# A change to a kernel

A Trainium2 kernel in raw Bass. Each change is traced through the code before it is run; then its result is given, and at the end why.

## The inputs

The reference program's inputs, by name, type and shape:

~~~text
x: float32 [12500, 64]
src: int32 [200000]
dst: int32 [200000]
edge_attr_32: float32 [200000, 32]
edge_weight: float32 [200000]
edge_weight_n2: float32 [200000]
L0_gnn_Wf1: float32 [160, 64]
L0_gnn_bf1: float32 [64]
L0_gnn_Ws1: float32 [160, 64]
L0_gnn_bs1: float32 [64]
L0_gnn_gw1: float32 [64]
L0_gnn_gb1: float32 [64]
L0_gnn_gm1: float32 [64]
L0_gnn_Wf2: float32 [160, 64]
L0_gnn_bf2: float32 [64]
L0_gnn_Ws2: float32 [160, 64]
L0_gnn_bs2: float32 [64]
L0_gnn_gw2: float32 [64]
L0_gnn_gb2: float32 [64]
L0_gnn_gm2: float32 [64]
L1_gnn_W: float32 [64, 64]
L1_gnn_b: float32 [64]
L1_gnn_deg_coeff: float32 [2]
L1_gnn_coeff_param: float32 [3]
L1_gnn_scale_param: float32 [1]
~~~

## The kernel

This version passes the check below. Parts that the changes do not touch are left out, as marked.

~~~python
from contextlib import ExitStack
import numpy as np
import concourse.bass as bass
from concourse import mybir
P = 128
N, E, D, DA = 12500, 200000, 64, 32
TILES = 4
COLS = TILES * P
NT = -(-N // P)
NP = NT * P
GROUPS = 2 * (-(-E // (4 * COLS)))
PAIRS = GROUPS // 2
HALF = GROUPS * COLS
EP = 2 * HALF
SLOTS = 2 * TILES
CH = 7
CHUNKS = NT // CH
CP = CHUNKS // 2
CW = CH * D
SEARCH = 448
SC_COLS = 5
S_COLS = 100
SEARCHES = S_COLS // (2 * SC_COLS)
ACCS = 4
RUNS = SLOTS // ACCS
AROWS = NP + P
PADS_FROM = (N - (P - 1) * NT) * D
ZW = AROWS // P * D // 2
ZI = 49 * D
CLEARS = 2 * ACCS + 1 + EP // P * D // ZI
GATE_MIN = -44.0
EPS = 1e-5
SIM_EPS = 1e-8
SLOPE = 0.01
assert NT % (2 * CH) == 0 and SEARCH * SEARCH == EP and NT + 1 <= S_COLS and N > (P - 1) * NT
ALU = mybir.AluOpType
ACT = mybir.ActivationFunctionType
AX = mybir.AxisListType
F32 = mybir.dt.float32
I32 = mybir.dt.int32
BF16 = mybir.dt.bfloat16
ds = bass.ds
class Steps:
    def __init__(self, engine, sem):
        self.engine, self.sem, self.total, self.k, self.at = engine, sem, 0, 0, 0
    def begin(self, trip=0, per=0):
        self.at, self.k = self.total + trip * per, 0
    def end(self, trips=1, per=None):
        assert per is None or per == self.k, (per, self.k)
        self.total += trips * self.k
        self.at, self.k = self.total, 0
    def then(self, instruction):
        self.k += 1
        instruction.then_inc(self.sem, 1)
        self.engine.wait_ge(self.sem, self.at + self.k)
def gnn(nc, x, dst_rows, dst_blocks, dst_prev, block_last, seam_dst, src_g, src_e, dst_e, adj_e, deg_e,
        attr_t, conv, W, b, deg_coeff, coeff_param, scale_param, out):
    with ExitStack() as ctx:
        def sb(name, shape, dt=F32):
            return ctx.enter_context(nc.sbuf_tensor(name, shape, dt))
        def psum(name, shape):
            return ctx.enter_context(nc.psum_tensor(name, shape, F32))
        def sem(name):
            return ctx.enter_context(nc.semaphore(name))
        def two(name):
            return [sem(f"{name}_{i}") for i in range(2)]
        def dram(name, shape, dt=F32):
            return nc.dram_tensor(name, shape, dt).ap()
        inj_d = dram("first_edge_rows", [EP + P, D])
        sums_d = dram("running_sums", [EP + 1, D])
# ... lines 71 to 75 left out
        sums_groups = sums_d[0:EP].rearrange("(g p r) f -> g p (r f)", p=P, r=SLOTS)
        same_groups = same_d.rearrange("(g c) -> g c", c=COLS)
        ident = sb("ident", [P, P])
        ones = sb("ones", [P, P])
        before = sb("before", [P, P])
        zeros = sb("zeros", [P, ZW])
        node_id_i = sb("node_id_i", [P, S_COLS], I32)
        node_id = sb("node_id", [P, S_COLS])
        drop_i = sb("drop_i", [P, 2], I32)
        drop = sb("drop", [P, 2])
        w_dst = sb("w_dst", [P, 2, 2, P])
        w_src = sb("w_src", [P, 2, 2, P])
        w_attr = sb("w_attr", [2 * DA + 1, 2, 2, P])
        norm_w = sb("norm_w", [P, 2, 3, D])
# ... lines 90 to 93 left out
        first_idx = sb("first_idx", [P, NT])
# ... lines 95 to 97 left out
        H = sb("H", [P, NT * D])
        X = sb("X", [P, NT * D])
        put_nodes = sb("put_nodes", [P, 2, CH], I32)
        get_nodes = sb("get_nodes", [P, 2, CH], I32)
        stage = sb("stage", [P, 2, CW])
# ... lines 103 to 116 left out
        G = sb("G", [P, 2, SLOTS * D])
        xd_t = sb("xd_t", [P, 2, COLS])
        arena = sb("arena", [P, 17600])
        def carve():
            at = [0]
            def tile(*shape, dt=F32):
                n = int(np.prod(shape))
                view = arena[:, at[0]:at[0] + n]
                at[0] += n
                if dt != F32:
                    view = view.bitcast(dt)
                names = "abc"[:len(shape)]
                sizes = dict(zip(names[1:], shape[1:]))
                return view.rearrange(f"p ({' '.join(names)}) -> p {' '.join(names)}", **sizes) if len(shape) > 1 else view
            return tile
        tile = carve()
        dst_now, dst_was, src_i, dst_i = (tile(GROUPS * SLOTS, dt=I32) for _ in range(4))
        deg, deg_tmp = tile(GROUPS * SLOTS), tile(GROUPS * SLOTS)
        last_i, last_f, junk = tile(SEARCH, dt=I32), tile(SEARCH), tile(SEARCH)
        block_rows = tile(2, SC_COLS, SEARCH, dt=I32)
        search = tile(2, 3, SC_COLS)
        block_of, first, valid = tile(S_COLS), tile(S_COLS), tile(NT)
        same_all = sb("same_all", [P, EP // P], BF16)
        block_idx = sb("block_idx", [P, 2, SC_COLS], I32)
        tile = carve()
        squares = tile(NT * D)
        xs_t = tile(2, COLS)
        gv = tile(2, 2, COLS)
        soft, msg = tile(COLS), tile(COLS)
        sum_t = tile(2, COLS)
# ... lines 147 to 163 left out
        s_nodes = sem("x_loaded")
        s_search = sem("search_inputs_loaded")
        s_edges = sem("edge_scalars_loaded")
        s_weights = sem("weights_loaded")
        s_zeros = sem("zeros_set")
        s_tiles = sem("weight_tiles_zeroed")
        s_pool = sem("pool_constants")
        s_cleared = sem("tables_cleared")
        s_same_set = sem("same_set")
        s_same = sem("same_stored")
        s_dve = sem("dve_steps")
        s_act = sem("act_steps")
        s_ptick = sem("pool_waited")
        s_atick = sem("act_waited")
        s_petick = sem("pe_waited")
        s_bidx = sem("block_idx_ready")
        s_rows = two("block_rows_gathered")
        s_deg = sem("deg_ready")
        s_dega = sem("deg_activated")
        s_setup = sem("setup_done")
        s_pnodes = sem("put_nodes_ready")
        s_stage = sem("stage_ready")
        s_scat = sem("node_columns_scattered")
        s_table = two("chunk_stored")
# ... lines 188 to 245 left out
        by_sp = [s_table, s_out_st, s_stored]
        def done(rnd, h, buf, back=0):
            return h * 2 + (rnd * GROUPS + buf + 3 - back)
        def cdone(rnd, h, buf, back=0):
            return h * 2 + (rnd * CHUNKS + buf + 3 - back)
        def scattered(rnd, h, buf, column=CH):
            return h * (32 * CH) + 16 * (rnd * NT + buf * CH + column)
        def tabled(rnd, h, back=0):
            return h * 16 + 16 * (rnd * CP + 2 - back)
        def stored(rnd, h, back=0):
            return h * 16 + 16 * (rnd * PAIRS + 2 - back)
        def loaded(layer, h):
            return h * 48 + 48 * (layer * PAIRS + 1)
        def loaded_one(amount, layer, h):
            return h * amount + amount * (layer * PAIRS + 1)
        def gathered(layer, h):
            return h * (16 * SLOTS) + 16 * SLOTS * (layer * PAIRS + 1)
        def added(h, buf, run):
            return h * (16 * SLOTS) + 16 * (buf * SLOTS + run * ACCS) // 2
        def put_before(engine, h, buf):
            for half in range(2):
                if not at_start(h):
                    engine.wait_ge(s_added[half], added(h, buf, 0) - 8 * SLOTS)
        def at_start(h):
            return isinstance(h, int) and h == 0
        def all_trips(engine, body, trips):
            body(0)
            with engine.Fori(1, trips) as i:
                body(i)
        def chunk(h, buf):
            return ds(h * (2 * CW) + buf * CW, CW)
        def ccols(h, buf):
            return ds(h * (2 * CH) + buf * CH, CH)
        def nodes(ap):
            return ap.rearrange("(p t) f -> p (t f)", p=P)
        def by_node(ap):
            return ap.rearrange("p (c f) -> p c f", f=D)
        def across(ap, n):
            return ap.unsqueeze(1).to_broadcast([P, n, ap.shape[1]])
        def along(ap, n):
            return ap.unsqueeze(2).to_broadcast([P, ap.shape[1], n])
        def turned(ap, j):
            return ap.rearrange("p (q j) -> p q j", j=TILES)[:, :, j]
        def pipeline(engine, *stages, steps=None, per=0):
            def step(i, buf):
                for stage_, lag in stages:
                    h = i + (buf - lag) // 2
                    if not isinstance(h, int) or 0 <= h < PAIRS:
                        stage_(h, (buf - lag) % 2)
            lags = [lag for _, lag in stages]
            head, tail = max(1, -(-max(lags) // 2)), PAIRS - -(min(lags) // 2)
            if steps:
                steps.begin()
            for k in range(2 * head):
                step(k // 2, k % 2)
            if steps:
                steps.end()
            with engine.Fori(head, tail) as i:
                if steps:
                    steps.begin(i - head, per)
                step(i, 0)
                step(i, 1)
            if steps:
                steps.end(tail - head, per)
                steps.begin()
            for k in range(2 * tail, GROUPS + max(lags)):
                step(k // 2, k % 2)
            if steps:
                steps.end()
        block = ctx.enter_context(nc.Block())
        @block.sync
        def _(sp):
            def load(out_, in_, s):
                sp.dma_start(out_, in_).then_inc(s, 16)
# ... lines 320 to 348 left out
            for layer in range(3):
                sp.wait_ge(s_scat, 16 * NT * (layer + 1))
                sp.wait_ge(s_sget, 16 * (layer + 1))
                load(inj_d[1:2, :], seam_get[0:1, :], s_sput)
                sp.wait_ge(s_sput, 16 * (layer + 1))
                def load_idx(h, buf):
                    if not at_start(h):
                        if layer < 2:
                            sp.wait_ge(s_gath[buf], gathered(layer, h - 1))
                        else:
                            sp.wait_ge(s_used, done(0, h, buf, 2))
                    load(idx[:, buf], src_g[:, ds((h * 2 + buf) * SLOTS, SLOTS)], s_idx[buf])
                def load_group(h, buf):
                    g = h * 2 + buf
                    sp.wait_ge(s_scan, done(layer, h, buf, 2))
                    load(inj[:, buf], inj_groups[ds(g, 1)].rearrange("a p c -> p (a c)"), s_load[buf])
                    load_same(same, s_load, g, buf)
                    if layer < 2:
                        sp.wait_ge(s_gates, done(layer, h, buf, 2))
                        load(attr[0:2 * DA, buf], attr_t[ds(g, 1)].rearrange("a k c -> k (a c)"), s_attr[buf])
                def load_same(tile_, s, g, buf):
                    for half in range(2):
                        load(tile_[half * D:(half + 1) * D, buf],
                             same_groups[ds(g + half * GROUPS, 1), :].to_broadcast([D, COLS]), s[buf])
                def load_again(h, buf):
                    sp.wait_ge(s_sumt, done(layer, h, buf, 2))
                    load_same(same_sum, s_same_sum, h * 2 + buf, buf)
                def store_sums(h, buf):
                    g = h * 2 + buf
                    sp.wait_ge(s_sums, done(layer, h, buf))
                    load(sums_groups[ds(g, 1)].rearrange("a p c -> p (a c)"), sums[:, buf], s_stored[buf])
# ... lines 380 to 387 left out
                for buf in range(2):
                    sp.wait_ge(s_stored[buf], stored(layer, PAIRS - 1))
                load(seam_row[:], sums_d[EP - 2:EP - 1, :].to_broadcast([P, D]), s_seam)
                table_out = nodes((h_d, wh_d)[layer])
                with sp.Fori(0, CP) as i:
                    for buf in range(2):
                        sp.wait_ge(s_stage, cdone(layer + 1, i, buf))
                        load(table_out[:, chunk(i, buf)], stage[:, buf], s_table[buf])
                if layer == 0:
                    sp.wait_ge(s_hcopy, cdone(0, CP - 1, 1))
                    load(H[P - 1:P, PADS_FROM:NT * D], zeros[0:1, 0:NT * D - PADS_FROM], s_pads)
            for half in range(2):
                sp.wait_ge(s_added[half], 8 * GROUPS * SLOTS)
            with sp.Fori(0, CP) as i:
                for buf in range(2):
                    sp.wait_ge(s_fused, cdone(0, i, buf, 2))
                    for a in range(ACCS):
                        load(fin[:, buf, a], nodes(acc_d[a][0:NP])[:, chunk(i, buf)], s_fin[buf])
                for buf in range(2):
                    sp.wait_ge(s_result, cdone(0, i, buf))
                    load(nodes(out)[:, chunk(i, buf)], z[:, buf], s_out_st[buf])
            for buf in range(2):
                sp.wait_ge(s_out_st[buf], 16 * (CP + 1))
        @block.gpsimd
        def _(pool):
            pool.memset(ident[:], 0.0).then_inc(s_pool, 1)
            pool.memset(before[:], 1.0).then_inc(s_pool, 1)
            pool.wait_ge(s_pool, 2)
            pool.affine_select(out=ident[:], in_=ident[:], compare_op=ALU.not_equal, fill=1.0, base=0,
                               pattern=[[-1, P]], channel_multiplier=1).then_inc(s_pool, 1)
            pool.affine_select(out=before[:], in_=before[:], compare_op=ALU.is_gt, fill=0.0, base=0,
                               pattern=[[-1, P]], channel_multiplier=1).then_inc(s_pool, 1)
            pool.iota(node_id_i[:], pattern=[[1, S_COLS]], base=0, channel_multiplier=NT).then_inc(s_pool, 1)
            pool.iota(drop_i[:, 0:1], pattern=[[1, 1]], base=EP, channel_multiplier=1).then_inc(s_pool, 1)
            pool.iota(drop_i[:, 1:2], pattern=[[1, 1]], base=NP, channel_multiplier=1).then_inc(s_pool, 1)
            def wait(s, value):
                pool.wait_ge(s, value)
                pool.sem_inc(s_ptick, 1)
            def gather(out_, table_in, index, s):
                pool.indirect_dma_start(out_, None, table_in, bass.IndirectOffsetOnAxis(ap=index, axis=0)).then_inc(s, 16)
            with pool.Fori(0, SEARCHES) as i:
                for buf in range(2):
                    wait(s_bidx, cdone(0, i, buf))
                    for c in range(SC_COLS):
                        gather(block_rows[:, buf, c], dst_blocks, block_idx[:, buf, c:c + 1], s_rows[buf])
            for layer in range(3):
                if layer == 0:
                    pool.wait_ge(s_cleared, 16 * CLEARS)
                def put_rows(h):
                    for buf in range(2):
                        wait(s_pnodes, cdone(layer, h, buf))
                        wait(s_stage, cdone(layer, h, buf))
                        for c in range(CH):
                            if layer or buf or c or not at_start(h):
                                wait(s_scat, scattered(layer, h, buf, c))
                            pool.indirect_dma_start(
                                inj_d, bass.IndirectOffsetOnAxis(ap=put_nodes[:, buf, c:c + 1], axis=0),
                                stage[:, buf, c * D:(c + 1) * D], None).then_inc(s_scat, 16)
                all_trips(pool, put_rows, CP)
                table_in = (x, h_d, wh_d)[layer]
                if layer:
                    for buf in range(2):
                        pool.wait_ge(s_table[buf], tabled(layer - 1, CP - 1))
                else:
                    pool.wait_ge(s_edges, 16 * 8)
                if layer:
                    pool.wait_ge(s_sput, 16 * layer)
                gather(seam_get[:], table_in, seam_idx[:], s_sget)
                def gather_group(h, buf, first=0, to=SLOTS):
                    if first == 0:
                        wait(s_idx[buf], h * 16 + 16 * (layer * PAIRS + 1))
                        if layer < 2:
                            wait(s_gt, done(layer, h, buf, 2))
                        else:
                            wait(s_used, done(0, h, buf, 2))
                    for k in range(first, to):
                        gather(G[:, buf, k * D:(k + 1) * D], table_in, idx[:, buf, k:k + 1], s_gath[buf])
                def add_run(h, buf, run):
                    if run == 0:
                        wait(s_pidx, done(0, h, buf))
                        wait(s_put, done(0, h, buf))
                    for a in range(ACCS):
                        half = a // (ACCS // 2)
                        if a % (ACCS // 2) == 0 and (run or buf or not at_start(h)):
                            wait(s_added[half], added(h, buf, run))
                        k = run * ACCS + a
                        pool.indirect_dma_start(
                            acc_d[a], bass.IndirectOffsetOnAxis(ap=put_idx[:, buf, k:k + 1], axis=0),
                            put[:, buf, k * D:(k + 1) * D], None, compute_op=ALU.add).then_inc(s_added[half], 16)
                if layer == 2:
                    split = SLOTS - ACCS // 2
                    pipeline(pool, (lambda h, buf: gather_group(h, buf, 0, split), 0),
                             (lambda h, buf: add_run(h, buf, 0), 2),
                             (lambda h, buf: gather_group(h, buf, split, SLOTS), 0),
                             (lambda h, buf: add_run(h, buf, 1), 2))
                    break
                with pool.Fori(0, PAIRS) as i:
                    for buf in range(2):
                        gather_group(i, buf)
                for buf in range(2):
                    pool.wait_ge(s_stored[buf], stored(layer, PAIRS - 1))
                with pool.Fori(0, CP) as i:
                    for buf in range(2):
                        wait(s_gnodes, cdone(layer, i, buf))
                        for c in range(CH):
                            gather(agg[:, buf, c * D:(c + 1) * D], sums_d, get_nodes[:, buf, c:c + 1], s_agg[buf])
        @block.tensor
        def _(pe):
            pe.wait_ge(s_pool, 7)
            pe.wait_ge(s_weights, 16 * (2 * 19 + 2))
            def turn_inj(layer, h, buf):
                pe.wait_ge(s_load[buf], loaded(layer, h))
                pe.wait_ge(s_scan, done(layer, h, buf, 1))
                for j in range(TILES):
                    mm = pe.transpose(turned(ps_inj, j), inj[:, buf, j * P:(j + 1) * P], ident[:])
                mm.then_inc(s_injt, 1)
            for layer in range(2):
                def turn_rows(h, buf):
                    turn_inj(layer, h, buf)
                    pe.wait_ge(s_gath[buf], gathered(layer, h))
                    pe.wait_ge(s_xs, done(layer, h, buf, 1))
                    for j in range(TILES):
                        mm = pe.transpose(turned(ps_g, j), G[:, buf, j * P:(j + 1) * P], ident[:])
                    mm.then_inc(s_gt, 1)
# ... lines 512 to 523 left out
                def turn_sums(h, buf):
                    pe.wait_ge(s_sumt, done(layer, h, buf))
                    pe.wait_ge(s_sums, done(layer, h, buf, 1))
                    for j in range(TILES):
                        mm = pe.transpose(ps_out[:, j * P:(j + 1) * P], turned(sum_t[:, buf], j), ident[:])
                    mm.then_inc(s_turned, 1)
# ... lines 530 to 534 left out
            with pe.Fori(0, CP) as i:
                for buf in range(2):
                    pe.wait_ge(s_z, cdone(0, i, buf))
                    pe.wait_ge(s_ztc, cdone(0, i, buf, 1))
                    pe.sem_inc(s_petick, 1)
                    for c in range(CH):
                        mm = pe.transpose(ps_gv[0:D, 0, c // TILES, c % TILES * P:(c % TILES + 1) * P],
                                          z[:, buf, c * D:(c + 1) * D], ident[:])
                    mm.then_inc(s_zt, 1)
                    pe.wait_ge(s_ztc, cdone(0, i, buf))
                    pe.wait_ge(s_whc, cdone(0, i, buf, 1))
                    for c in range(CH):
                        mm = pe.matmul(ps_out[:, c * D:(c + 1) * D], x2_t[:, buf, c * P:(c + 1) * P], w_lin[:],
# ... lines 548 to 550 left out
            def turn_src_dst(h, buf):
                turn_inj(2, h, buf)
                pe.wait_ge(s_srcf, done(0, h, buf))
                pe.wait_ge(s_equal, done(0, h, buf, 2))
                for k in range(SLOTS):
                    mm = pe.transpose(spread[:, buf, k], src_f[:, buf, k:k + 1].to_broadcast([P, P]), ident[:])
                mm.then_inc(s_srcb, 1)
                pe.wait_ge(s_scan, done(2, h, buf))
                pe.wait_ge(s_sq, done(0, h, buf, 1))
                for j in range(TILES):
                    mm = pe.transpose(ps_g[:, j * P:(j + 1) * P], turned(xd_t[:, buf], j), ident[:])
                mm.then_inc(s_wt, 1)
            def combine(h, buf):
                pe.wait_ge(s_equal, done(0, h, buf))
                pe.wait_ge(s_wm, done(0, h, buf))
                pe.wait_ge(s_put, done(0, h, buf, 1))
                for k in range(SLOTS):
                    mm = pe.matmul(ps_out[:, k * D:(k + 1) * D], equal[:, buf, k * P:(k + 1) * P],
                                   w_msg[:, buf, k * D:(k + 1) * D], start=True, stop=True)
                mm.then_inc(s_comb, 1)
            pipeline(pe, (turn_src_dst, 0), (combine, 1))
        @block.scalar
        def _(act):
            steps = Steps(act, s_act)
            act.wait_ge(s_zeros, 1)
            for a in range(ACCS):
                rows_a = acc_d[a].rearrange("(p r) f -> p (r f)", p=P)
                for k in range(2):
                    act.dma_start(rows_a[:, k * ZW:(k + 1) * ZW], zeros[:]).then_inc(s_cleared, 16)
            act.dma_start(sums_d[EP:EP + 1, :], zeros[0:1, 0:D]).then_inc(s_cleared, 16)
            inj_rows = inj_d[0:EP].rearrange("(p r) f -> p (r f)", p=P)
            with act.Fori(0, EP // P * D // ZI) as i:
                act.dma_start(inj_rows[:, ds(i * ZI, ZI)], zeros[:, 0:ZI]).then_inc(s_cleared, 16)
            def wait(s, value):
                act.wait_ge(s, value)
                act.sem_inc(s_atick, 1)
            act.wait_ge(s_deg, 1)
            steps.begin()
            steps.then(nc.scalar.activation(deg_tmp, deg_tmp, ACT.Exp))
# ... lines 590 to 594 left out
            for layer in range(2):
                def copy_rows(h, buf):
                    act.wait_ge(s_gt, done(layer, h, buf))
                    act.wait_ge(s_gates, done(layer, h, buf, 2))
                    nc.scalar.copy(xs_t[:, buf], ps_g[:]).then_inc(s_xs, 1)
                def gates(h, buf):
                    act.wait_ge(s_gates, done(layer, h, buf))
                    act.wait_ge(s_msg, done(layer, h, buf, 2))
                    steps.then(nc.scalar.activation(gv[:, buf, 1], ps_gv[:, buf, 1], ACT.Abs))
                    act.wait_ge(s_fold, done(layer, h, buf))
                    both = gv[:, buf].rearrange("p k c -> p (k c)")
                    steps.then(nc.scalar.activation(both, both, ACT.Exp, scale=-1.0))
                    steps.then(nc.scalar.activation(both, both, ACT.Ln, bias=1.0))
                    nc.scalar.activation(both[:, 0:COLS], both[:, 0:COLS], ACT.Exp, scale=-1.0).then_inc(s_lns, 1)
                def copy_sums(h, buf):
                    act.wait_ge(s_turned, done(layer, h, buf))
                    act.wait_ge(s_stored[buf], stored(layer, h, 1))
                    nc.scalar.copy(sums[:, buf], ps_out[:]).then_inc(s_sums, 1)
# ... lines 613 to 616 left out
                if layer == 0:
                    with act.Fori(0, CP) as i:
                        for buf in range(2):
                            wait(s_stage, cdone(1, i, buf))
                            nc.scalar.copy(H[:, chunk(i, buf)], stage[:, buf]).then_inc(s_hcopy, 1)
                    continue
                with act.Fori(0, CP) as i:
                    for buf in range(2):
                        act.wait_ge(s_lnv, cdone(0, i, buf))
                        nc.scalar.activation(small[:, buf, 2], small[:, buf, 2], ACT.Sqrt).then_inc(s_lnr, 1)
                        wait(s_z, cdone(0, i, buf))
                        nc.scalar.copy(H[:, chunk(i, buf)], z[:, buf]).then_inc(s_hcopy, 1)
                        act.wait_ge(s_zt, cdone(0, i, buf))
                        act.wait_ge(s_wh, cdone(0, i, buf, 2))
                        for k, n in ((0, TILES * P), (1, (CH - TILES) * P)):
                            c = nc.scalar.copy(x2_t[0:D, buf, k * COLS:k * COLS + n], ps_gv[0:D, 0, k, 0:n])
                        c.then_inc(s_ztc, 1)
                        act.wait_ge(s_wh, cdone(0, i, buf))
                        act.wait_ge(s_scat, scattered(2, i, buf - 2))
                        act.wait_ge(s_table[buf], tabled(1, i, 1))
                        nc.scalar.copy(stage[:, buf], ps_out[:, 0:CW]).then_inc(s_stage, 1)
                        nc.scalar.copy(X[:, chunk(i, buf)], ps_out[:, 0:CW]).then_inc(s_whc, 1)
            def dst_rows(h, buf):
                act.wait_ge(s_wt, done(0, h, buf))
                act.wait_ge(s_wm, done(0, h, buf, 2))
                nc.scalar.copy(wc[:, buf], ps_g[:]).then_inc(s_wc, 1)
                act.wait_ge(s_n2, done(0, h, buf, 1))
                nc.scalar.activation(sq[:, 0:SLOTS * D], ps_g[:], ACT.Square)
            def copy_put(h, buf):
                act.wait_ge(s_comb, done(0, h, buf))
                put_before(act, h, buf)
                nc.scalar.copy(put[:, buf], ps_out[:]).then_inc(s_put, 1)
            def src_squares(h, buf):
                act.wait_ge(s_gath[buf], gathered(2, h))
                nc.scalar.activation(sq[:, SLOTS * D:], G[:, buf], ACT.Square).then_inc(s_sq, 1)
                act.wait_ge(s_n2, done(0, h, buf))
                nc.scalar.activation(dots[:, 3], dots[:, 3], ACT.Sqrt).then_inc(s_nn, 1)
            pipeline(act, (dst_rows, 0), (copy_put, 1), (src_squares, 0))
            with act.Fori(0, CP) as i:
                for buf in range(2):
                    act.wait_ge(s_lnv, cdone(1, i, buf))
                    nc.scalar.activation(small[:, buf, 2], small[:, buf, 2], ACT.Sqrt).then_inc(s_lnr, 1)
        @block.vector
        def _(dve):
            v = nc.vector
            steps = Steps(dve, s_dve)
            then = steps.then
            v.memset(zeros[:], 0.0).then_inc(s_zeros, 1)
            for s in by_two:
                dve.sem_inc(s, 2)
# ... lines 667 to 678 left out
            v.tensor_tensor(same_all[:], dst_now, dst_was, ALU.is_equal).then_inc(s_same_set, 1)
            then(v.tensor_copy(last_f, last_i))
            dve.wait_ge(s_pool, 7)
            then(v.tensor_copy(node_id[:], node_id_i[:]))
            then(v.tensor_copy(drop[:], drop_i[:]))
            steps.end()
            def find_block(h, buf):
                at = ds(h * (2 * SC_COLS) + buf * SC_COLS, SC_COLS)
                then(v.tensor_scalar(search[:, buf, 0], node_id[:, at], 0.0, None, ALU.add))
                for c in range(SC_COLS):
                    then(v.tensor_scalar(junk, last_f, search[:, buf, 0, c:c + 1], 0.0, ALU.is_lt, ALU.add,
                                         accum_out=search[:, buf, 1, c:c + 1]))
                then(v.tensor_scalar(search[:, buf, 2], search[:, buf, 1], float(SEARCH - 1), None, ALU.min))
                v.tensor_scalar(block_idx[:, buf], search[:, buf, 2], 0.0, None, ALU.add).then_inc(s_bidx, 1)
            def find_edge(h, buf):
                dve.wait_ge(s_rows[buf], h * (16 * SC_COLS) + 16 * SC_COLS)
                for c in range(SC_COLS):
                    then(v.tensor_scalar(junk, block_rows[:, buf, c], search[:, buf, 0, c:c + 1], 0.0, ALU.is_lt,
                                         ALU.add, accum_out=search[:, buf, 1, c:c + 1]))
                then(v.scalar_tensor_tensor(first[:, ds(h * (2 * SC_COLS) + buf * SC_COLS, SC_COLS)], search[:, buf, 2],
                                            float(SEARCH), search[:, buf, 1], ALU.mult, ALU.add))
            def lagged(now, later, trips, per):
                steps.begin()
                now(0, 0)
                steps.end()
                with dve.Fori(0, trips - 1) as i:
                    steps.begin(i, per)
                    now(i, 1)
                    later(i, 0)
                    now(i + 1, 0)
                    later(i, 1)
                steps.end(trips - 1, per)
                steps.begin()
                now(trips - 1, 1)
                later(trips - 1, 0)
                later(trips - 1, 1)
                steps.end()
            lagged(find_block, find_edge, SEARCHES, 26)
            steps.begin()
            f, e = first[:, 0:NT], first[:, 1:NT + 1]
            then(v.tensor_tensor(valid, e, f, ALU.is_gt))
            then(v.scalar_tensor_tensor(valid, node_id[:, 0:NT], float(N), valid, ALU.is_lt, ALU.mult))
            row = squares[:, 0:NT]
            then(v.tensor_scalar(row, f, float(HALF), float(EP - 1), ALU.is_ge, ALU.mult))
            then(v.scalar_tensor_tensor(row, f, 2.0, row, ALU.mult, ALU.subtract))
            then(v.scalar_tensor_tensor(first_idx[:], row, drop[:, 0:1], valid, ALU.subtract, ALU.mult))
            then(v.tensor_scalar(first_idx[:], first_idx[:], drop[:, 0:1], None, ALU.add))
            then(v.tensor_scalar(row, e, float(HALF), float(EP - 1), ALU.is_gt, ALU.mult))
            then(v.scalar_tensor_tensor(row, e, 2.0, row, ALU.mult, ALU.subtract))
            then(v.scalar_tensor_tensor(last_idx[:], row, float(EP + 2), valid, ALU.subtract, ALU.mult))
            then(v.tensor_scalar(last_idx[:], last_idx[:], float(EP), None, ALU.add))
            then(v.tensor_scalar(seam[:], f, float(HALF), None, ALU.is_lt))
            then(v.scalar_tensor_tensor(seam[:], e, float(HALF), seam[:], ALU.is_gt, ALU.mult))
            dve.wait_ge(s_edges, 16 * 8)
            then(v.tensor_scalar(deg, deg, coef_in[:, 0:1], coef_in[:, 1:2], ALU.mult, ALU.add))
            then(v.scalar_tensor_tensor(deg_tmp, deg, -1.0, deg, ALU.mult, ALU.min))
            then(v.tensor_reduce(coef[:, 4:5], coef_in[:, 2:5], AX.X, ALU.max))
            then(v.tensor_scalar(coef[:, 0:3], coef_in[:, 2:5], coef[:, 4:5], None, ALU.subtract))
            v.scalar_tensor_tensor(coef[:, 3:4], coef_in[:, 5:6], -1.0, coef_in[:, 5:6], ALU.mult,
                                   ALU.min).then_inc(s_deg, 1)
            steps.end()
            dve.wait_ge(s_nodes, 32)
            def stage_idx(rnd, h, buf):
                if rnd or not at_start(h):
                    dve.wait_ge(s_scat, scattered(rnd, h, buf - 2))
                v.tensor_scalar(put_nodes[:, buf], first_idx[:, ccols(h, buf)], 0.0, None,
                                ALU.add).then_inc(s_pnodes, 1)
            def stage_x(h):
                for buf in range(2):
                    stage_idx(0, h, buf)
                    v.tensor_scalar(stage[:, buf], X[:, chunk(h, buf)], 1.0, None, ALU.mult).then_inc(s_stage, 1)
            all_trips(dve, stage_x, CP)
            steps.begin()
            dve.wait_ge(s_dega, 1)
            then(v.scalar_tensor_tensor(deg, deg, 0.0, deg_tmp, ALU.max, ALU.add))
            then(v.tensor_tensor(deg_tmp, src_i, dst_i, ALU.not_equal))
            then(v.tensor_tensor(weight[:], weight[:], deg, ALU.mult))
            then(v.tensor_tensor(weight[:], weight[:], deg_tmp, ALU.mult))
# ... lines 757 to 764 left out
            def carry_dst(layer, h, buf):
                dve.wait_ge(s_injt, done(layer, h, buf))
                dve.wait_ge(s_load[buf], loaded(layer, h))
                if layer < 2:
                    dve.wait_ge(s_gates, done(layer, h, buf, 2))
                else:
                    dve.wait_ge(s_wt, done(0, h, buf, 2))
                dve.wait_ge(s_scan, done(layer, h, buf, 1))
                v.tensor_tensor_scan(xd_t[:, buf], same[:, buf], ps_inj[:], xd_t[:, 1 - buf, COLS - 1:COLS],
                                     ALU.mult, ALU.add).then_inc(s_scan, 1)
            def layer_norm(t, rnd, h, buf):
                m = small[:, buf]
                then(v.tensor_reduce(m[:, 0], by_node(t), AX.X, ALU.add))
                then(v.tensor_scalar(m[:, 1], m[:, 0], -1.0 / D, None, ALU.mult))
                then(v.tensor_tensor(t, by_node(t), along(m[:, 1], D), ALU.add))
                then(v.tensor_tensor(tmp[:], t, t, ALU.mult))
                then(v.tensor_reduce(m[:, 3], by_node(tmp[:]), AX.X, ALU.add))
                v.tensor_scalar(m[:, 2], m[:, 3], 1.0 / D, EPS, ALU.mult, ALU.add).then_inc(s_lnv, 1)
                dve.wait_ge(s_lnr, cdone(rnd, h, buf))
                then(v.reciprocal(m[:, 4], m[:, 2]))
                return v.tensor_tensor(t, by_node(t), along(m[:, 4], D), ALU.mult)
            for layer in range(2):
                def carry(h, buf):
                    carry_dst(layer, h, buf)
                def fold(h, buf):
                    dve.wait_ge(s_gates, done(layer, h, buf))
                    v.tensor_scalar(gv[:, buf, 0], ps_gv[:, buf, 0], GATE_MIN, None, ALU.max).then_inc(s_fold, 1)
                def messages(h, buf):
                    dve.wait_ge(s_lns, done(layer, h, buf))
# ... lines 794 to 804 left out
                def stage_get(h, buf):
                    v.tensor_scalar(get_nodes[:, buf], last_idx[:, ccols(h, buf)], 0.0, None,
                                    ALU.add).then_inc(s_gnodes, 1)
                def add_sums(h, buf):
                    hc = H[:, chunk(h, buf)]
                    then(v.tensor_tensor(by_node(tmp[:]), along(seam[:, ccols(h, buf)], D),
                                         across(seam_row[:], CH), ALU.mult))
                    dve.wait_ge(s_agg[buf], h * (16 * CH) + 16 * CH * (layer * CP + 1))
                    then(v.tensor_tensor(hc, hc, agg[:, buf], ALU.add))
                    then(v.tensor_tensor(hc, hc, tmp[:], ALU.add))
                    then(v.tensor_tensor(total[:], total[:], hc, ALU.add))
# ... lines 816 to 848 left out
                with dve.Fori(0, CP) as i:
                    steps.begin(i, 4 if layer == 0 else 20)
                    for buf in range(2):
# ... lines 852 to 855 left out
                        if layer == 0:
                            dve.wait_ge(s_table[buf], tabled(0, i, 1))
                            dve.wait_ge(s_hcopy, cdone(0, i, buf, 2))
                            v.scalar_tensor_tensor(stage[:, buf], tmp[:], SLOPE, tmp[:], ALU.mult,
                                                   ALU.max).then_inc(s_stage, 1)
                            dve.wait_ge(s_stage, cdone(1, i, buf))
                            continue
                        dve.wait_ge(s_zt, cdone(0, i, buf, 2))
                        dve.wait_ge(s_hcopy, cdone(1, i, buf, 2))
                        then(v.scalar_tensor_tensor(z[:, buf], tmp[:], SLOPE, tmp[:], ALU.mult, ALU.max))
                        then(v.tensor_tensor(z[:, buf], z[:, buf], X[:, chunk(i, buf)], ALU.add))
# ... lines 867 to 869 left out
            def last_layer(i):
                for buf in range(2):
                    carry_dst(2, i, buf)
                    dve.wait_ge(s_idx[buf], i * 16 + 16 * (2 * PAIRS + 1))
                    dve.wait_ge(s_srcb, done(0, i, buf, 2))
                    v.tensor_copy(src_f[:, buf], idx[:, buf]).then_inc(s_srcf, 1)
# ... lines 876 to 886 left out
                    put_before(dve, i, buf)
                    v.tensor_scalar(put_idx[:, buf], dots[:, 8], drop_node, None, ALU.add).then_inc(s_pidx, 1)
                    dve.wait_ge(s_wc, done(0, i, buf))
                    dve.wait_ge(s_gath[buf], gathered(2, i))
# ... lines 891 to 895 left out
                    then(v.tensor_tensor(dots[:, 4], dots[:, 1], dots[:, 2], ALU.mult))
                    v.tensor_scalar(dots[:, 3], dots[:, 4], SIM_EPS * SIM_EPS, None, ALU.max).then_inc(s_n2, 1)
                    dve.wait_ge(s_nn, done(0, i, buf))
                    then(v.reciprocal(dots[:, 5], dots[:, 3]))
# ... lines 900 to 928 left out
_OUT = (N, D)
def kernel(**inputs):
# ... lines 931 to 933 left out
    def edges(w, fill):
        padded = np.full((EP,) + w.shape[1:], fill, w.dtype)
        padded[:E] = w
        return padded
    def by_slot(w):
        return np.ascontiguousarray(w.reshape(2, GROUPS, P, TILES).transpose(2, 1, 3, 0).reshape(P, -1))
# ... lines 940 to 952 left out
    for layer in (1, 2):
# ... lines 954 to 961 left out
    ap = {k: nc.dram_tensor(f"in_{k}", w.shape, mybir.dt.from_np(w.dtype), kind="ExternalInput").ap()
          for k, w in arrays.items()}
    out = nc.dram_tensor("out", [NP, D], F32, kind="ExternalOutput").ap()
# ... lines 965 to 971 left out
~~~

## The check

Each version is built for the chip and then run in the instruction-level simulator with its race detector on. The run must end, and the outputs must be finite and agree with the reference within bounds. A version can fail by a data race, a semaphore race, a deadlock, NaN or inf, wrong values, a read of memory that it has not written, or a refusal by the build. The simulator fills memory that was never written with NaN and refuses most reads of bytes that still belong to an earlier tile. The race detector takes semaphore waits and drains, with what follows from them, as order. Queue order serves between TensorE's matmuls and transposes, except in the row-tile case below; on another engine it does not order a compute instruction's write after an earlier compute instruction's read, whatever the distance. It also counts as data races, when nothing orders them, two engines on one PSUM bank and 32-partition quadrant, reads included; two matmuls from different row tiles of one tiling mode into one bank and quadrant; and two Pool instructions in which different Q7 cores both read or both write the same 16 partitions, the cores being counted from each operand's start partition. A wait on an engine's compute instruction covers its earlier compute instructions. Most reads of SBUF or PSUM bytes last written under another tensor's name are refused, padding included.

## Change 1, to the kernel above

~~~diff
--- before.py
+++ after.py
@@ -18,21 +18,19 @@
 CP = CHUNKS // 2
 CW = CH * D
 SEARCH = 448
-SC_COLS = 5
-S_COLS = 100
-SEARCHES = S_COLS // (2 * SC_COLS)
 ACCS = 4
 RUNS = SLOTS // ACCS
 AROWS = NP + P
 PADS_FROM = (N - (P - 1) * NT) * D
 ZW = AROWS // P * D // 2
 ZI = 49 * D
-CLEARS = 2 * ACCS + 1 + EP // P * D // ZI
+CLEARS = EP // P * D // ZI
+CLEARS_OUT = 3
 GATE_MIN = -44.0
 EPS = 1e-5
 SIM_EPS = 1e-8
 SLOPE = 0.01
-assert NT % (2 * CH) == 0 and SEARCH * SEARCH == EP and NT + 1 <= S_COLS and N > (P - 1) * NT
+assert NT % (2 * CH) == 0 and SEARCH * SEARCH == EP and RUNS == 2 and N > (P - 1) * NT
 ALU = mybir.AluOpType
 ACT = mybir.ActivationFunctionType
 AX = mybir.AxisListType
@@ -79,8 +77,8 @@
         ones = sb("ones", [P, P])
         before = sb("before", [P, P])
         zeros = sb("zeros", [P, ZW])
-        node_id_i = sb("node_id_i", [P, S_COLS], I32)
-        node_id = sb("node_id", [P, S_COLS])
+        node_id_i = sb("node_id_i", [P, NT + 1], I32)
+        node_id = sb("node_id", [P, NT + 1])
         drop_i = sb("drop_i", [P, 2], I32)
         drop = sb("drop", [P, 2])
         w_dst = sb("w_dst", [P, 2, 2, P])
@@ -133,11 +131,11 @@
         dst_now, dst_was, src_i, dst_i = (tile(GROUPS * SLOTS, dt=I32) for _ in range(4))
         deg, deg_tmp = tile(GROUPS * SLOTS), tile(GROUPS * SLOTS)
         last_i, last_f, junk = tile(SEARCH, dt=I32), tile(SEARCH), tile(SEARCH)
-        block_rows = tile(2, SC_COLS, SEARCH, dt=I32)
-        search = tile(2, 3, SC_COLS)
-        block_of, first, valid = tile(S_COLS), tile(S_COLS), tile(NT)
+        block_rows = tile(2, CH, SEARCH, dt=I32)
+        search = tile(2, 3, CH)
+        first, valid, row = tile(NT + 1), tile(NT), tile(NT)
         same_all = sb("same_all", [P, EP // P], BF16)
-        block_idx = sb("block_idx", [P, 2, SC_COLS], I32)
+        block_idx = sb("block_idx", [P, 2, CH], I32)
         tile = carve()
         squares = tile(NT * D)
         xs_t = tile(2, COLS)
@@ -168,7 +166,8 @@
         s_zeros = sem("zeros_set")
         s_tiles = sem("weight_tiles_zeroed")
         s_pool = sem("pool_constants")
-        s_cleared = sem("tables_cleared")
+        s_cleared = sem("first_edge_rows_cleared")
+        s_tables = sem("other_tables_cleared")
         s_same_set = sem("same_set")
         s_same = sem("same_stored")
         s_dve = sem("dve_steps")
@@ -178,6 +177,8 @@
         s_petick = sem("pe_waited")
         s_bidx = sem("block_idx_ready")
         s_rows = two("block_rows_gathered")
+        s_end_idx = sem("end_block_idx_ready")
+        s_end_rows = sem("end_block_gathered")
         s_deg = sem("deg_ready")
         s_dega = sem("deg_activated")
         s_setup = sem("setup_done")
@@ -286,14 +287,14 @@
             return ap.unsqueeze(2).to_broadcast([P, ap.shape[1], n])
         def turned(ap, j):
             return ap.rearrange("p (q j) -> p q j", j=TILES)[:, :, j]
-        def pipeline(engine, *stages, steps=None, per=0):
+        def pipeline(engine, *stages, steps=None, per=0, pairs=PAIRS):
             def step(i, buf):
                 for stage_, lag in stages:
                     h = i + (buf - lag) // 2
-                    if not isinstance(h, int) or 0 <= h < PAIRS:
+                    if not isinstance(h, int) or 0 <= h < pairs:
                         stage_(h, (buf - lag) % 2)
             lags = [lag for _, lag in stages]
-            head, tail = max(1, -(-max(lags) // 2)), PAIRS - -(min(lags) // 2)
+            head, tail = max(1, -(-max(lags) // 2)), pairs - -(min(lags) // 2)
             if steps:
                 steps.begin()
             for k in range(2 * head):
@@ -308,7 +309,7 @@
             if steps:
                 steps.end(tail - head, per)
                 steps.begin()
-            for k in range(2 * tail, GROUPS + max(lags)):
+            for k in range(2 * tail, 2 * pairs + max(lags)):
                 step(k // 2, k % 2)
             if steps:
                 steps.end()
@@ -417,7 +418,7 @@
                                pattern=[[-1, P]], channel_multiplier=1).then_inc(s_pool, 1)
             pool.affine_select(out=before[:], in_=before[:], compare_op=ALU.is_gt, fill=0.0, base=0,
                                pattern=[[-1, P]], channel_multiplier=1).then_inc(s_pool, 1)
-            pool.iota(node_id_i[:], pattern=[[1, S_COLS]], base=0, channel_multiplier=NT).then_inc(s_pool, 1)
+            pool.iota(node_id_i[:], pattern=[[1, NT + 1]], base=0, channel_multiplier=NT).then_inc(s_pool, 1)
             pool.iota(drop_i[:, 0:1], pattern=[[1, 1]], base=EP, channel_multiplier=1).then_inc(s_pool, 1)
             pool.iota(drop_i[:, 1:2], pattern=[[1, 1]], base=NP, channel_multiplier=1).then_inc(s_pool, 1)
             def wait(s, value):
@@ -425,25 +426,30 @@
                 pool.sem_inc(s_ptick, 1)
             def gather(out_, table_in, index, s):
                 pool.indirect_dma_start(out_, None, table_in, bass.IndirectOffsetOnAxis(ap=index, axis=0)).then_inc(s, 16)
-            with pool.Fori(0, SEARCHES) as i:
-                for buf in range(2):
-                    wait(s_bidx, cdone(0, i, buf))
-                    for c in range(SC_COLS):
-                        gather(block_rows[:, buf, c], dst_blocks, block_idx[:, buf, c:c + 1], s_rows[buf])
+            pool.wait_ge(s_end_idx, 1)
+            gather(block_rows[:, 1, 0], dst_blocks, block_idx[:, 1, 0:1], s_end_rows)
+            def find_column(h, buf, c):
+                if c == 0:
+                    wait(s_bidx, cdone(0, h, buf))
+                gather(block_rows[:, buf, c], dst_blocks, block_idx[:, buf, c:c + 1], s_rows[buf])
+            def put_column(layer, h, buf, c):
+                if c == 0:
+                    wait(s_pnodes, cdone(layer, h, buf))
+                    wait(s_stage, cdone(layer, h, buf))
+                if layer or buf or c or not at_start(h):
+                    wait(s_scat, scattered(layer, h, buf, c))
+                else:
+                    pool.wait_ge(s_cleared, 16 * CLEARS)
+                pool.indirect_dma_start(
+                    inj_d, bass.IndirectOffsetOnAxis(ap=put_nodes[:, buf, c:c + 1], axis=0),
+                    stage[:, buf, c * D:(c + 1) * D], None).then_inc(s_scat, 16)
             for layer in range(3):
-                if layer == 0:
-                    pool.wait_ge(s_cleared, 16 * CLEARS)
-                def put_rows(h):
-                    for buf in range(2):
-                        wait(s_pnodes, cdone(layer, h, buf))
-                        wait(s_stage, cdone(layer, h, buf))
-                        for c in range(CH):
-                            if layer or buf or c or not at_start(h):
-                                wait(s_scat, scattered(layer, h, buf, c))
-                            pool.indirect_dma_start(
-                                inj_d, bass.IndirectOffsetOnAxis(ap=put_nodes[:, buf, c:c + 1], axis=0),
-                                stage[:, buf, c * D:(c + 1) * D], None).then_inc(s_scat, 16)
-                all_trips(pool, put_rows, CP)
+                stages = []
+                for c in range(CH):
+                    if layer == 0:
+                        stages.append((lambda h, buf, c=c: find_column(h, buf, c), 0))
+                    stages.append((lambda h, buf, c=c: put_column(layer, h, buf, c), 0 if layer else 3))
+                pipeline(pool, *stages, pairs=CP)
                 table_in = (x, h_d, wh_d)[layer]
                 if layer:
                     for buf in range(2):
@@ -484,6 +490,7 @@
                 with pool.Fori(0, PAIRS) as i:
                     for buf in range(2):
                         gather_group(i, buf)
+                pool.wait_ge(s_tables, 16 * (2 * ACCS + 1))
                 for buf in range(2):
                     pool.wait_ge(s_stored[buf], stored(layer, PAIRS - 1))
                 with pool.Fori(0, CP) as i:
@@ -573,14 +580,20 @@
         def _(act):
             steps = Steps(act, s_act)
             act.wait_ge(s_zeros, 1)
+            inj_rows = inj_d[0:EP].rearrange("(p r) f -> p (r f)", p=P)
+            def clear_rows(i):
+                act.dma_start(inj_rows[:, ds(i * ZI, ZI)], zeros[:, 0:ZI]).then_inc(s_cleared, 16)
+            for i in range(CLEARS_OUT):
+                clear_rows(i)
+            with act.Fori(CLEARS_OUT, CLEARS) as i:
+                act.wait_ge(s_cleared, i * 16 - 16 * (CLEARS_OUT - 1))
+                clear_rows(i)
+            act.wait_ge(s_cleared, 16 * CLEARS)
             for a in range(ACCS):
                 rows_a = acc_d[a].rearrange("(p r) f -> p (r f)", p=P)
                 for k in range(2):
-                    act.dma_start(rows_a[:, k * ZW:(k + 1) * ZW], zeros[:]).then_inc(s_cleared, 16)
-            act.dma_start(sums_d[EP:EP + 1, :], zeros[0:1, 0:D]).then_inc(s_cleared, 16)
-            inj_rows = inj_d[0:EP].rearrange("(p r) f -> p (r f)", p=P)
-            with act.Fori(0, EP // P * D // ZI) as i:
-                act.dma_start(inj_rows[:, ds(i * ZI, ZI)], zeros[:, 0:ZI]).then_inc(s_cleared, 16)
+                    act.dma_start(rows_a[:, k * ZW:(k + 1) * ZW], zeros[:]).then_inc(s_tables, 16)
+            act.dma_start(sums_d[EP:EP + 1, :], zeros[0:1, 0:D]).then_inc(s_tables, 16)
             def wait(s, value):
                 act.wait_ge(s, value)
                 act.sem_inc(s_atick, 1)
@@ -682,47 +695,53 @@
             then(v.tensor_copy(node_id[:], node_id_i[:]))
             then(v.tensor_copy(drop[:], drop_i[:]))
             steps.end()
-            def find_block(h, buf):
-                at = ds(h * (2 * SC_COLS) + buf * SC_COLS, SC_COLS)
-                then(v.tensor_scalar(search[:, buf, 0], node_id[:, at], 0.0, None, ALU.add))
-                for c in range(SC_COLS):
+            def stage_idx(rnd, h, buf):
+                if rnd or not at_start(h):
+                    dve.wait_ge(s_scat, scattered(rnd, h, buf - 2))
+                v.tensor_scalar(put_nodes[:, buf], first_idx[:, ccols(h, buf)], 0.0, None,
+                                ALU.add).then_inc(s_pnodes, 1)
+            def find_blocks(at, buf, n):
+                then(v.tensor_scalar(search[:, buf, 0, 0:n], node_id[:, at], 0.0, None, ALU.add))
+                for c in range(n):
                     then(v.tensor_scalar(junk, last_f, search[:, buf, 0, c:c + 1], 0.0, ALU.is_lt, ALU.add,
                                          accum_out=search[:, buf, 1, c:c + 1]))
-                then(v.tensor_scalar(search[:, buf, 2], search[:, buf, 1], float(SEARCH - 1), None, ALU.min))
-                v.tensor_scalar(block_idx[:, buf], search[:, buf, 2], 0.0, None, ALU.add).then_inc(s_bidx, 1)
-            def find_edge(h, buf):
-                dve.wait_ge(s_rows[buf], h * (16 * SC_COLS) + 16 * SC_COLS)
-                for c in range(SC_COLS):
+                then(v.tensor_scalar(search[:, buf, 2, 0:n], search[:, buf, 1, 0:n], float(SEARCH - 1), None, ALU.min))
+                return v.tensor_scalar(block_idx[:, buf, 0:n], search[:, buf, 2, 0:n], 0.0, None, ALU.add)
+            def find_edges(at, buf, n):
+                for c in range(n):
                     then(v.tensor_scalar(junk, block_rows[:, buf, c], search[:, buf, 0, c:c + 1], 0.0, ALU.is_lt,
                                          ALU.add, accum_out=search[:, buf, 1, c:c + 1]))
-                then(v.scalar_tensor_tensor(first[:, ds(h * (2 * SC_COLS) + buf * SC_COLS, SC_COLS)], search[:, buf, 2],
-                                            float(SEARCH), search[:, buf, 1], ALU.mult, ALU.add))
-            def lagged(now, later, trips, per):
-                steps.begin()
-                now(0, 0)
-                steps.end()
-                with dve.Fori(0, trips - 1) as i:
-                    steps.begin(i, per)
-                    now(i, 1)
-                    later(i, 0)
-                    now(i + 1, 0)
-                    later(i, 1)
-                steps.end(trips - 1, per)
-                steps.begin()
-                now(trips - 1, 1)
-                later(trips - 1, 0)
-                later(trips - 1, 1)
-                steps.end()
-            lagged(find_block, find_edge, SEARCHES, 26)
+                then(v.scalar_tensor_tensor(first[:, at], search[:, buf, 2, 0:n], float(SEARCH),
+                                            search[:, buf, 1, 0:n], ALU.mult, ALU.add))
+            def find_block(h, buf):
+                find_blocks(ccols(h, buf), buf, CH).then_inc(s_bidx, 1)
+            def find_edge(h, buf):
+                dve.wait_ge(s_rows[buf], h * (16 * CH) + 16 * CH)
+                find_edges(ccols(h, buf), buf, CH)
+            def stage_x(h, buf):
+                now = ccols(h, buf)
+                f, e, ok, r, idx_now = (w[:, at] for w, at in (
+                    (first, now), (first, ds(h * (2 * CH) + buf * CH + 1, CH)), (valid, now), (row, now),
+                    (first_idx, now)))
+                then(v.tensor_tensor(ok, e, f, ALU.is_gt))
+                then(v.scalar_tensor_tensor(ok, node_id[:, now], float(N), ok, ALU.is_lt, ALU.mult))
+                then(v.tensor_scalar(r, f, float(HALF), float(EP - 1), ALU.is_ge, ALU.mult))
+                then(v.scalar_tensor_tensor(r, f, 2.0, r, ALU.mult, ALU.subtract))
+                then(v.scalar_tensor_tensor(idx_now, r, drop[:, 0:1], ok, ALU.subtract, ALU.mult))
+                then(v.tensor_scalar(idx_now, idx_now, drop[:, 0:1], None, ALU.add))
+                stage_idx(0, h, buf)
+                v.tensor_scalar(stage[:, buf], X[:, chunk(h, buf)], 1.0, None, ALU.mult).then_inc(s_stage, 1)
+            steps.begin()
+            end = slice(NT, NT + 1)
+            find_blocks(end, 1, 1).then_inc(s_end_idx, 1)
+            dve.wait_ge(s_end_rows, 16)
+            find_edges(end, 1, 1)
+            steps.end()
+            dve.wait_ge(s_nodes, 32)
+            pipeline(dve, (find_block, 0), (find_edge, 1), (stage_x, 2), steps=steps, per=2 * (CH + 2 + CH + 1 + 6),
+                     pairs=CP)
             steps.begin()
             f, e = first[:, 0:NT], first[:, 1:NT + 1]
-            then(v.tensor_tensor(valid, e, f, ALU.is_gt))
-            then(v.scalar_tensor_tensor(valid, node_id[:, 0:NT], float(N), valid, ALU.is_lt, ALU.mult))
-            row = squares[:, 0:NT]
-            then(v.tensor_scalar(row, f, float(HALF), float(EP - 1), ALU.is_ge, ALU.mult))
-            then(v.scalar_tensor_tensor(row, f, 2.0, row, ALU.mult, ALU.subtract))
-            then(v.scalar_tensor_tensor(first_idx[:], row, drop[:, 0:1], valid, ALU.subtract, ALU.mult))
-            then(v.tensor_scalar(first_idx[:], first_idx[:], drop[:, 0:1], None, ALU.add))
             then(v.tensor_scalar(row, e, float(HALF), float(EP - 1), ALU.is_gt, ALU.mult))
             then(v.scalar_tensor_tensor(row, e, 2.0, row, ALU.mult, ALU.subtract))
             then(v.scalar_tensor_tensor(last_idx[:], row, float(EP + 2), valid, ALU.subtract, ALU.mult))
@@ -737,17 +756,6 @@
             v.scalar_tensor_tensor(coef[:, 3:4], coef_in[:, 5:6], -1.0, coef_in[:, 5:6], ALU.mult,
                                    ALU.min).then_inc(s_deg, 1)
             steps.end()
-            dve.wait_ge(s_nodes, 32)
-            def stage_idx(rnd, h, buf):
-                if rnd or not at_start(h):
-                    dve.wait_ge(s_scat, scattered(rnd, h, buf - 2))
-                v.tensor_scalar(put_nodes[:, buf], first_idx[:, ccols(h, buf)], 0.0, None,
-                                ALU.add).then_inc(s_pnodes, 1)
-            def stage_x(h):
-                for buf in range(2):
-                    stage_idx(0, h, buf)
-                    v.tensor_scalar(stage[:, buf], X[:, chunk(h, buf)], 1.0, None, ALU.mult).then_inc(s_stage, 1)
-            all_trips(dve, stage_x, CP)
             steps.begin()
             dve.wait_ge(s_dega, 1)
             then(v.scalar_tensor_tensor(deg, deg, 0.0, deg_tmp, ALU.max, ALU.add))
~~~

### Trace

1. Diff in order.
 - Constants: `SC_COLS`, `S_COLS` and `SEARCHES` go, `CLEARS` becomes `EP // P * D // ZI`, `CLEARS_OUT = 3` is new, and the assert names `RUNS == 2`.
 - `node_id_i` and `node_id` become `[P, NT + 1]`.
 - Arena: `block_rows` is `(2, CH, SEARCH)`, `search` is `(2, 3, CH)`, `first` is `NT + 1`, `row` is new, `block_of` goes.
 - `block_idx` is `[P, 2, CH]`.
 - Semaphores: `s_tables`, `s_end_idx` and `s_end_rows` are new.
 - `pipeline` gets `pairs`.
 - Pool: the iota narrows, an end gather is added, `find_column` and `put_column` interleave, and a wait on `s_tables` is added.
 - Act: row clears come first, throttled on `s_cleared`; table clears move to `s_tables`.
 - DVE: search, first-edge index and `stage_x` become one pipeline.

2. Numbers. NT = 98, CH = 7, CP = 7, EP = 200704 = 448 squared, and EP // P * D // ZI = 1568 * 64 // 3136 = 32, so `CLEARS` = 32. SLOTS = 8 and ACCS = 4, so RUNS = 2 and the assert holds.

3. Arena: 6 * 1568 = 9408, plus 3 * 448 gives 10752, plus 2 * 7 * 448 gives 17024, plus 42 gives 17066, plus 99 + 98 + 98 gives 17361. The arena has 17600 words, so it fits. `row` no longer borrows from `squares`, which overlays `dst_now`.

4. DVE pipeline, lags 0, 1, 2: head 1, tail 7.
 - Prologue: block(0,0); then block(0,1), edge(0,0).
 - Trip i = 1: block(1,0), edge(0,1), stage(0,0); block(1,1), edge(1,0), stage(0,1).
 - Trip i = 6: block(6,0), edge(5,1), stage(5,0); block(6,1), edge(6,0), stage(5,1).
 - Tail, k = 14 and 15: edge(6,1), stage(6,0); stage(6,1).
 Each chunk occurs once. Steps per trip: 2 * (9 + 8 + 6) = 46, which equals `per`.

5. Does `stage_x` read an unwritten `first`? stage(0,0) reads columns 1 to 7; column 7 comes from edge(0,1), which runs just before it and ends in `then`. stage(6,1) reads column 98, written before the loop by `find_edges(end, 1, 1)`. All columns are there.

6. Are `block_idx` and `search` overwritten while read? block(1,0) comes after edge(0,0), which waited `s_rows[0]` at 112, so all seven gathers of chunk (0,0) have landed and its index reads are over. For the end column, DVE waits `s_end_rows` at 16 before `block_idx[:, 1]` or `search[:, 1]` is used again; Pool refills `block_rows[:, 1]` only after `s_bidx` reaches 4, raised after the end search's `then`. Ordered.

7. Pool, layer 0: lags 0 and 3, head 2, tail 7. `put_column(0, 0, 0, c)` comes in step (1,1) with the integer h = 0, so c = 0 takes `pool.wait_ge(s_cleared, 16 * CLEARS)`, that is 512. Trip i = 2 puts (0,1), waiting from 16 * 7 = 112, then (1,0) from 224. The tail, k = 14 to 16, puts (5,1), (6,0), (6,1). Layers 1 and 2 have lag 0 throughout, so chunks run 0 to 13. The counts agree with one scatter in flight at a time.

8. Can Pool and DVE block each other? Pool step k finds chunk k and puts chunk k - 3. That put needs DVE step k - 1, which needs rows of chunk k - 2 (Pool step k - 2) and scatters of chunk k - 5 (also Pool step k - 2). `s_bidx` for chunk k needs DVE step k - 1 only. No cycle here.

9. What value does `stage_idx` wait for in trip i = 1? There h is `i + (0 - 2) // 2`, a loop expression, so `at_start(h)` is False although h is 0 at run time. `scattered(0, h, -2)` gives 0 + 16 * (-14 + 7) = -112. With buf 1 it is 0. In the earlier version `all_trips` called the body with integer 0 and skipped this wait. A signed comparison passes -112 at once, which is also the desired meaning; an unsigned one would hold DVE for ever. The Trainium skill does not say which. This stays a possible fault.

10. Table clears: eight accumulator DMAs and one for row EP of `sums_d` make 9 * 16 = 144. Pool waits `s_tables` for `16 * (2 * ACCS + 1)` = 144 before the first gather from `sums_d`, and the layer 2 adds follow on the same Pool stream. The full count proves that all nine have landed, so the removed part of the `s_cleared` wait is replaced.

11. Throttled row clears on Act: `for i in range(CLEARS_OUT): clear_rows(i)` issues three DMAs, all incrementing `s_cleared` by 16. Trip i = 3 then does `act.wait_ge(s_cleared, i * 16 - 16 * (CLEARS_OUT - 1))`, 48 - 32 = 16, with up to 48 on the way. Which DMA supplies those 16? Trip i = 4 waits for 32 with four issued, and trip i = 31 for 464 with 31 issued (496). Each wait asks for two DMAs fewer than have been issued.

12. Does the queue order those completions? The Trainium skill's page "DMA: Bandwidth & Descriptors" says that completion is not FIFO per issuing engine, that a DMA posts its 16 as separate increments from engines that finish independently, and that when two DMAs in flight share one semaphore a count can be reached by a later DMA's early increments. So the value 16 can be met by clear 0, by clear 1, by clear 2 or by a mixture. Nothing between the three issues and the wait orders them.

13. Is the wait harmless because no data hangs on it? For data, yes: the clears write disjoint slices `ds(i * ZI, ZI)` from constant zeros, and the 512 waits on Act and Pool are full totals. But the check counts as a semaphore race a wait that different increments can meet, whatever follows it. In contrast, the printed waits on other DMA semaphores, such as `s_rows[buf]`, `s_scat` and `s_stored[buf]`, ask for everything issued on that semaphore so far; the earlier `s_cleared` wait did as well. This one does not.

14. The remaining places. `find_blocks` writes an fp32 result to int32 `block_idx`, the same conversion as before. `last_idx` still reads whole `first` and `valid`, after all of stage(6,1)'s `then` steps. `dve.wait_ge(s_nodes, 32)` now precedes the pipeline, ahead of the first read of `X`. Act reaches `s_deg` after its clears, which depend only on `zeros`. Whether a left-out line still names `block_of` cannot be seen.

15. Weighing. The under-total waits on `s_cleared` come near the start of Act's stream and exist on every schedule; the -112 wait comes later and fails only under one reading of negative values. The forecast is a semaphore race on `s_cleared` at the first throttled clear, with a hang on DVE as the lesser possibility.

Verdict before the run: it fails with a semaphore race (chance of passing: 20 in 100).

### Result

The version failed with a semaphore race.

~~~text
SemaphoreRace: Activation (I-4919) waits for semaphore $107 first_edge_rows_cleared >= 16, which can be met by Activation (I-2681) (incremented it to 16) and also by Activation (I-2683) (incremented it to 48): on hardware the wait may pass after either.
~~~

## Trying a fix

Steps 11 to 13 found it: the message's `first_edge_rows_cleared >= 16` is the i = 3 wait on `s_cleared` with 48 outstanding, which I-2681 or I-2683 can meet. One cure gives each in-flight clear its own semaphore; three keep `CLEARS_OUT` and let every wait ask for all issued there.

~~~diff
--- before.py
+++ after.py
@@ -167,5 +167,5 @@
         s_tiles = sem("weight_tiles_zeroed")
         s_pool = sem("pool_constants")
-        s_cleared = sem("first_edge_rows_cleared")
+        s_cleared = [sem(f"first_edge_rows_cleared_{i}") for i in range(CLEARS_OUT)]
         s_tables = sem("other_tables_cleared")
         s_same_set = sem("same_set")
@@ -440,5 +440,6 @@
                     wait(s_scat, scattered(layer, h, buf, c))
                 else:
-                    pool.wait_ge(s_cleared, 16 * CLEARS)
+                    for slot in range(CLEARS_OUT):
+                        pool.wait_ge(s_cleared[slot], 16 * -(-(CLEARS - slot) // CLEARS_OUT))
                 pool.indirect_dma_start(
                     inj_d, bass.IndirectOffsetOnAxis(ap=put_nodes[:, buf, c:c + 1], axis=0),
@@ -583,11 +584,11 @@
             inj_rows = inj_d[0:EP].rearrange("(p r) f -> p (r f)", p=P)
             def clear_rows(i):
-                act.dma_start(inj_rows[:, ds(i * ZI, ZI)], zeros[:, 0:ZI]).then_inc(s_cleared, 16)
-            for i in range(CLEARS_OUT):
+                act.dma_start(inj_rows[:, ds(i * ZI, ZI)], zeros[:, 0:ZI]).then_inc(s_cleared[i % CLEARS_OUT], 16)
+            for i in range(CLEARS):
+                if i >= CLEARS_OUT:
+                    act.wait_ge(s_cleared[i % CLEARS_OUT], 16 * (i // CLEARS_OUT))
                 clear_rows(i)
-            with act.Fori(CLEARS_OUT, CLEARS) as i:
-                act.wait_ge(s_cleared, i * 16 - 16 * (CLEARS_OUT - 1))
-                clear_rows(i)
-            act.wait_ge(s_cleared, 16 * CLEARS)
+            for slot in range(CLEARS_OUT):
+                act.wait_ge(s_cleared[slot], 16 * -(-(CLEARS - slot) // CLEARS_OUT))
             for a in range(ACCS):
                 rows_a = acc_d[a].rearrange("(p r) f -> p (r f)", p=P)
~~~

Clear i waits for all i // 3 earlier clears on its own semaphore, so no other increment can meet the wait. The final totals are 176, 176 and 160, which cover 11 + 11 + 10 = 32 clears. Two more semaphores and an unrolled loop are small risks. The larger one is hidden so far: the -112 wait of step 9 could hold DVE, although a signed comparison passes it. A pass is more likely. Chance of passing: 72 in 100.

The patched version stopped with an error in the simulator.

~~~text
ValueError: sem-ge-reg wait on semaphore #128 (node_columns_scattered) compares with register DVE_tmp_3475 = -112, which the hardware reads as unsigned 4294967184. A wait value must be between 0 and 2147483647.
~~~

### A second try, on top of the first

The semaphore race is gone; another fault that it hid now shows, the one step 9 left open. The message names `node_columns_scattered`, that is `s_scat`, and a wait value of -112. With lag 2, `pipeline` has head 1, so its loop's first trip, i = 1, runs `stage_x` for chunk (0, 0) with h as a loop expression. `at_start(h)` is False and `scattered(0, h, -2)` gives 16 * (-14 + 7) = -112, read unsigned. The stage list with `(stage_x, 2)` set it off. Chunk (0, 0) must run in the prologue with the integer 0. Lag 3 gives head 2 and puts it at k = 3; the loop then starts at chunk (0, 1), whose wait is for 0. No other printed wait of the pipelines goes negative.

~~~diff
--- before.py
+++ after.py
@@ -740,5 +740,5 @@
             steps.end()
             dve.wait_ge(s_nodes, 32)
-            pipeline(dve, (find_block, 0), (find_edge, 1), (stage_x, 2), steps=steps, per=2 * (CH + 2 + CH + 1 + 6),
+            pipeline(dve, (find_block, 0), (find_edge, 1), (stage_x, 3), steps=steps, per=2 * (CH + 2 + CH + 1 + 6),
                      pairs=CP)
             steps.begin()
~~~

The loop's waits become 0, 112, 224 and so on, and each trip still has 46 steps. Pool's put of chunk k - 3 now needs DVE step k, which needs gathers of chunk k - 1 and scatters of chunk k - 5, both from earlier Pool steps, so no cycle arises. The tail covers k = 14 to 16, so every chunk runs once. A further hidden fault in the later, untested parts is the remaining risk. Chance of passing: 82 in 100.

The patched version passed the check.

The run confirms that the two patches together clear both messages; the patched version was not run on a chip. They cure the faults: clear i waits for clear i - 3, so three clears may still be out, now in an unrolled loop. Lag 3 runs `stage_x` one step further behind `find_edge`. The first try's "a signed comparison passes it" does not apply: the value is read as unsigned. No other printed place needs mending.

## Why change 1 failed

The deciding rule for the race is in the message, since the check's text only names semaphore races: a wait must not be one that different increments can meet. An increment that the wait did not count is safe when ordered after the wait, or after the increments that it counted. Here the three clears in flight had neither order. Before the change, Pool waited only for the total of all the clears, so the missing order among them did not matter.

By the code, no wrong data would follow from this race on a chip: the early waits merely throttle disjoint writes from constant `zeros`, and Pool's first scatter still waited for all 512.

The second fault has its own rule, which the second message states: a wait value in a register is read as unsigned, so it must not be negative. Unlike the race, this one would hold DVE. Before the change, `all_trips` ran the first body with the integer 0, so `at_start(h)` skipped that wait.

The trace in hindsight. The forecast of a semaphore race was right. Steps 11 and 12 decided it: value 16 with 48 on the way, and no order among completions.

Step 13 is false where it says that waits such as `s_scat` "ask for everything issued on that semaphore so far". DVE's `stage_idx` for chunk (1,0) asks for 112 while Pool may already have issued the eighth scatter, total 128. What protects it is Pool's own wait for 112 before issuing that scatter.

Step 9 recounted -112 correctly but left its reading open, and step 15 ranked it as the lesser possibility. The run after the first try settled it: the value is read as unsigned and refused. In the patched version the first loop trip asks for 0 and then 112. Step 14 left `block_of` to left-out lines; the version evidently built.

To carry over. When a change throttles DMAs through a shared semaphore, compare each wait with everything that may have been issued on it before the wait passes. A wait below that total, with several unordered DMAs in flight, identifies none of them, even if no data depends on it. When a guard tests for an integer 0, also compute the wait value at the loop's first trip: it must not be negative.
